# A change to a kernel

A Trainium2 kernel in raw Bass. Each change is traced through the code before it is run; then its result is given, and at the end why.

## The inputs

The reference program's inputs, by name, type and shape:

~~~text
x: float32 [32, 64, 512]
ctx_1024: float32 [32, 64, 128]
mask_SxS2_ff0: float32 [64, 64]
L0_attn_in_proj_w: float32 [18560, 512]
L0_attn_conv_w: float32 [10240, 1, 4]
L0_attn_conv_b: float32 [10240]
L0_attn_dt_bias: float32 [128]
L0_attn_A_log: float32 [128]
L0_attn_D: float32 [128]
L0_attn_norm_w: float32 [8192]
L0_attn_out_w: float32 [512, 8192]
L0_ffn_A: float32 [4, 16, 512]
L0_ffn_B: float32 [4, 512, 16]
L0_ffn_Wr: float32 [4, 512]
~~~

## The kernel

This version passes the check below. Parts that the changes do not touch are left out, as marked.

~~~python
import numpy as np
import concourse.bass as bass
from concourse import mybir
from contextlib import ExitStack
P = 128
NSEQ, SEQ, HID = 32, 64, 512
TOKENS = NSEQ * SEQ
KT = HID // P
HEADS, HDIM, NSTATE, GROUPS, TAPS = 128, 64, 128, 8, 4
INTER = HEADS * HDIM
HPG = HEADS // GROUPS
CPG = INTER // GROUPS // P
TB = 512
NTB = TOKENS // TB
SPB = TB // SEQ
QT = TB // P
HALF = TB // 2
NHALF = TOKENS // HALF
ITERS = NTB * GROUPS
UNITS = 2 + 2 * CPG
CONVS = 2 + CPG
PARAMS = 5 * CONVS + CPG
KV, REP, HD = 8, 4, 16
EXPERTS, RANK = 4, 16
# ... lines 25 to 44 stand in the diff
    outer = ExitStack()
    with outer:
        def alloc(stack):
            def sb(name, shape, dt=F32):
                return stack.enter_context(nc.sbuf_tensor(name, shape, dt))
            return sb
        def sem(name):
            return outer.enter_context(nc.semaphore(name))
        sb = alloc(outer)
        id_sb = sb("id_sb", [P, P])
        half_neg = sb("half_neg", [P, QT])
        ones = sb("ones", [P, 1])
        p_in = [outer.enter_context(nc.psum_tensor(f"p_in{b}", [P, 512], F32)) for b in range(2)]
        p_y = outer.enter_context(nc.psum_tensor("p_y", [P, 2, 512], F32))
        p_out = [outer.enter_context(nc.psum_tensor(f"p_out{b}", [P, 512], F32)) for b in range(QT)]
        p_tr, p_ex = p_out[2], p_out[3]
        main = ExitStack()
        sb = alloc(main)
        w_ring = sb("w_ring", [P, RING_W, 2, KT, P], F32R)
        o_ring = sb("o_ring", [P, RING_O, 2, HID], F32R)
        raw_w = sb("raw_w", [P, RAW_W, KT * P])
# ... lines 66 to 78 stand in the diff
        cv = sb("cv", [P, 2, TB])
        x_t = sb("x_t", [P, 2, TB])
        x_tok = sb("x_tok", [P, 2, QT, P])
        sg = sb("sg", [P, 2, TB])
        t_y = sb("t_y", [P, 2, TB])
        g_f = sb("g_f", [P, 2, TB])
        g_hi = sb("g_hi", [P, 2, TB], F32R)
        g_lo = sb("g_lo", [P, 2, TB], F32R)
        g_sq = sb("g_sq", [P, 2, TB])
        ss = sb("ss", [P, TB])
# ... lines 89 to 95 left out
        sb = alloc(pro)
# ... lines 97 to 105 left out
        dtraw = sb("dtraw", [P, TOKENS])
        d_e = sb("d_e", [P, TOKENS])
        d_s = sb("d_s", [P, TOKENS])
        cum = sb("cum", [P, TOKENS])
        dtbs = sb("dtbs", [P, 1])
        als = sb("als", [P, 1])
# ... lines 112 to 115 left out
        sb = alloc(post)
# ... lines 117 to 157 left out
        const_in = sem("const_in"); const_cp = sem("const_cp"); par_in = sem("par_in")
        xt_in = [sem("xt_in0"), sem("xt_in1")]
        var_done = sem("var_done"); rstd_done = sem("rstd_done"); xn_done = sem("xn_done")
        xtr_done = sem("xtr_done"); xh_done = sem("xh_done"); xl_done = sem("xl_done")
        dtp_done = sem("dtp_done"); dtr_done = sem("dtr_done")
# ... lines 163 to 169 stand in the diff
        o_st = [sem(f"o_st{s}") for s in range(RING_O)]; o_ld = [sem(f"o_ld{s}") for s in range(RING_O)]
        xn_in = [sem("xn_in0"), sem("xn_in1")]; e_in = [sem("e_in0"), sem("e_in1")]; acc_in = [sem("acc_in0"), sem("acc_in1")]
        acc_st = sem("acc_st"); acc_done = sem("acc_done")
# ... lines 173 to 179 stand in the diff
        out_done = sem("out_done"); ms_done = sem("ms_done"); msv_done = sem("msv_done"); rms_done = sem("rms_done")
        dve_own = sem("dve_own"); act_own = sem("act_own"); tap_own = sem("tap_own"); ln_own = sem("ln_own")
        cst_done = sem("cst_done"); hold = sem("hold"); dts_done = sem("dts_done")
        post_const = sem("post_const"); tile_in = [sem("tile_in0"), sem("tile_in1")]; x2_in = sem("x2_in"); x2_done = sem("x2_done"); x2s_own = sem("x2s_own")
        lnb_own = sem("lnb_own"); varb_done = sem("varb_done"); rstdb_done = sem("rstdb_done")
        qn_done = sem("qn_done"); qt_done = sem("qt_done"); qtc_done = sem("qtc_done"); ct_done = sem("ct_done"); ctc_done = sem("ctc_done")
        v2_done = sem("v2_done"); kbd_done = sem("kbd_done"); qk_done = sem("qk_done"); sc_done = sem("sc_done"); mx_done = sem("mx_done")
        sub_done = sem("sub_done"); pexp_done = sem("pexp_done"); pt_done = sem("pt_done"); ptc_done = sem("ptc_done")
        pv_done = sem("pv_done"); at_read = sem("at_read"); sm_own = sem("sm_own"); rs_own = sem("rs_own")
        fn_done = sem("fn_done"); ft_done = sem("ft_done"); ftc_done = sem("ftc_done"); midp_done = sem("midp_done"); mid_done = sem("mid_done")
# ... lines 190 to 193 left out
        def first(n):
            return isinstance(n, int) and n == 0
        def final(n):
            return isinstance(n, int) and n == ITERS - 1
        def iterations(eng, body):
            for tb in range(NTB):
# ... lines 200 to 202 left out
                body(tb, GROUPS - 1)
        def ahead(g, v):
            return (g, v) if v < UNITS else (g + 1, v - UNITS)
        def units_of(step):
            return (RING_W, RING_W + 1) if step < 0 else (RING_W + 2 + 2 * step, RING_W + 3 + 2 * step)
# ... lines 208 to 214 stand in the diff
            step(1, 1)
            with eng.Fori(0, (NTILE - 4) // 2) as m:
                step(2 * m + 2, 0)
                step(2 * m + 3, 1)
            for t in range(NTILE - 2, NTILE + 2):
                step(t, t % 2)
        def expert_tiles(eng, first_part, second_part, ahead=False):
# ... lines 222 to 230 left out
            for t in range(NTILE - 2, NTILE):
                second_part(t, t % 2)
        def at_step(t, back):
# ... lines 234 to 241 stand in the diff
            def load_x(i):
                for h in range(2):
                    sp.wait_ge(xn_done, 2 * i + h + 1)
                    sp.dma_start(xt[:, h, :], x[bass.ds((2 * i + h) * P, P), :]).then_inc(xt_in[h], 16)
# ... lines 246 to 290 left out
            for b in range(2):
                sp.dma_start(acb[:, b, :, :], x[b * TB:(b + 1) * TB, :].rearrange("(h p) d -> p h d", p=P)).then_inc(acc_in[b], 16)
            for k in range(RING_W):
# ... lines 294 to 320 stand in the diff
                n = number(tb, g)
                more = not final(n)
                first_g = isinstance(g, int) and g == 0
                if first_g and 0 < tb < NTB - 1:
                    sp.wait_ge(in_done, UNITS * GROUPS * tb)
                    load_tokens(tb + 1)
                if first_g and tb == 1:
                    for s in range(RING_W):
                        sp.wait_ge(w_st[s], 16 * (GROUPS * UNITS // RING_W))
                    for s in range(RING_O):
                        sp.wait_ge(o_st[s], 16 * (GROUPS * CPG // RING_O))
                if isinstance(g, int) and g == GROUPS - 1 and 0 < tb < NTB - 1:
# ... lines 333 to 342 stand in the diff
                        if tb == 0 and not gone:
                            split_unit(gv, k)
                        elif not (gone and tb == NTB - 1):
                            sp.wait_ge(in_done, UNITS * n + v - RING_W + 1)
                            if tb == 0:
                                sp.wait_ge(w_st[k % RING_W], 16 * (GROUPS * UNITS // RING_W))
                            load_weights(gv % GROUPS if isinstance(gv, int) else gv, k)
                    for w in outs_of(step):
                        go, c = (g, w) if w < CPG else (g + 1, w - CPG)
                        gone = go >= GROUPS if isinstance(go, int) else False
                        if tb == 0 and not gone:
                            split_out(go, c)
                        elif not (gone and tb == NTB - 1):
                            sp.wait_ge(out_done, CPG * n + w - RING_O + 1)
# ... lines 357 to 365 stand in the diff
                            .then_inc(acc_st, 16)
            for tb in range(2):
                load_tokens(tb)
            for blk in range(2):
                load_decay(0, 0, blk)
            iterations(sp, body)
            sp.wait_ge(acc_done, ITERS)
            sp.dma_start(ACC[(NTB - 1) * TB:NTB * TB, :].rearrange("(h p) d -> p h d", p=P), acb[:, (NTB - 1) % 2, :, :]) \
                .then_inc(acc_st, 16)
            sp.wait_ge(acc_st, 16 * NTB)
# ... lines 376 to 393 left out
            with sp.Fori(0, NTILE // 2) as m:
                for par in range(2):
                    sp.wait_ge(yo_done, 2 * m + par + 3)
                    sp.dma_start(out[bass.ds((2 * m + par) * P, P), :], yo[:, par, :]).then_inc(out_st[par], 16)
            for par in range(2):
                sp.wait_ge(out_st[par], 16 * (NTILE // 2 + 1))
        @block.tensor
# ... lines 401 to 407 stand in the diff
                    pe.wait_ge(xn_done, 2 * i + h + 3)
                    for k in range(KT):
                        ins = nc.tensor.transpose(p_in[h][:, k * P:(k + 1) * P], xnt[:, h, k * P:(k + 1) * P], id_sb[:, :])
                    ins.then_inc(xtr_done, 1)
                for h in range(2):
                    pe.wait_ge(xl_done, 2 * i + h + 1)
                    dst = p_out[h][:, 0:P]
                    j = 0
                    for wa_, xa in ((0, 0), (0, 1), (1, 0)):
                        for k in range(KT):
                            ins = mm(dst, wd[:, wa_, k, :], xln[:, h, xa, k, :], j == 0, j == 3 * KT - 1)
# ... lines 419 to 429 stand in the diff
                else:
                    pe.wait_ge(w_ld[k % RING_W], 16 * ((UNITS // RING_W) * (n - GROUPS) + k // RING_W + 1))
                c = (k - 2) // 2
                if k == 0:
                    pe.wait_ge(xn_in[tb % 2], 32 * (tb // 2 + 1))
                    if not first(n):
# ... lines 436 to 446 left out
                for w, a in ((0, 0), (0, 1), (1, 0)):
                    for kt in range(KT):
# ... lines 449 to 465 stand in the diff
                for q in range(QT):
                    for s in range(2):
                        ins = mm(p_y[s * SEQ:(s + 1) * SEQ, 0, q * SEQ:(q + 1) * SEQ], bv[:, s, q, :], cvw[:, s, q, :], True, True)
                ins.then_inc(cb_done, 1)
            def to_tokens(c, n):
                pe.wait_ge(silu_done, CONVS * n + 3 + c)
                pe.wait_ge(gate_done, CPG * n + c + 1)
                for q in range(QT):
# ... lines 474 to 490 stand in the diff
                        for s in range(2):
                            h = (2 * c + hl) % 8
# ... lines 493 to 499 stand in the diff
                    if tb == 0:
                        pe.wait_ge(olo_done, CPG * n + c + 1)
                    else:
                        pe.wait_ge(o_ld[c % RING_O], 16 * ((CPG // RING_O) * (n - GROUPS) + c // RING_O + 1))
# ... lines 504 to 506 left out
                for h in tiles:
                    tok = slice(h * P, (h + 1) * P)
                    for j, (ga, wo) in enumerate(((g_hi, 0), (g_hi, 1), (g_lo, 0))):
                        ins = mm(p_out[h][:, :], ga[:, c % 2, tok], o_ring[:, c % RING_O, wo, :], c == 0 and j == 0, c == CPG - 1 and j == 2)
                if tiles[-1] == QT - 1:
# ... lines 512 to 524 stand in the diff
                begun = not first(n)
                back = (tb - 1 if isinstance(g, int) and g == 0 else tb, n - 1)
# ... lines 527 to 540 stand in the diff
                if begun:
                    project(CPG - 1, *back, range(0, 2))
# ... lines 543 to 547 left out
                if begun:
                    project(CPG - 1, *back, range(2, QT))
                to_tokens(1, n)
                for k in range(2, CPG):
# ... lines 552 to 563 stand in the diff
            heads(CPG - 1, ITERS - 1)
            project(CPG - 2, NTB - 1, ITERS - 1)
            project(CPG - 1, NTB - 1, ITERS - 1)
            mean_squares(ITERS - 1)
            pe.wait_ge(acc_done, ITERS)
            pe.wait_ge(post_const, 16 * 7)
            def scores(t, par):
# ... lines 571 to 573 left out
                for r in range(REP):
                    bank = p_y[:, r, :] if r < 2 else p_out[r - 2][:, :]
                    for s in range(2):
                        rows = slice(s * SEQ, (s + 1) * SEQ)
                        ins = mm(bank[rows, :], q_t[:, par, r, rows], kbd[:, s, :, :], True, True)
                    ins.then_inc(qk_done, 1)
            def transposed(t, par):
                pe.wait_ge(qn_done, t + 1)
                pe.wait_ge(at_read, t + 1)
                for r in range(REP):
                    ins = nc.tensor.transpose(p_in[0][:, r * P:(r + 1) * P], qn[:, par, r * P:(r + 1) * P], id_sb[:, :])
# ... lines 585 to 589 left out
            def probs(t, par):
                pe.wait_ge(pexp_done, t + 1)
                for r in range(REP):
# ... lines 593 to 596 left out
                    for gp in range(KV // 2):
                        ins = nc.tensor.transpose(bank[:, gp * P:(gp + 1) * P], pv[:, gp * P:(gp + 1) * P], id_sb[:, :])
                    ins.then_inc(pt_done, 1)
            def values(t, par):
# ... lines 601 to 604 left out
                for r in range(REP):
                    for gp in range(KV // 2):
                        for s in range(2):
                            rows = slice(s * SEQ, (s + 1) * SEQ)
# ... lines 609 to 611 left out
            def experts_in(t):
# ... lines 613 to 615 left out
                for k in range(KT):
                    ins = nc.tensor.transpose(p_ex[:, k * P:(k + 1) * P], fn[:, k * P:(k + 1) * P], id_sb[:, :])
                ins.then_inc(ft_done, 1)
            def low_rank(t):
                pe.wait_ge(ftc_done, t + 1)
                for k in range(KT):
                    ins = mm(p_ex[:, 0:MIDW + EXPERTS], f_t[:, k, :], wa[:, k, :], k == 0, k == KT - 1)
                ins.then_inc(midp_done, 1)
            def step(t, par):
# ... lines 625 to 643 left out
            def delta(t, par):
                pe.wait_ge(mtc_done, t + 3)
                pe.wait_ge(yo_done, t + 1)
                mm(p_out[par][:, :], m_t[:, par, :], wb[:, :], True, True).then_inc(dl_done, 1)
            expert_tiles(pe, gated, delta)
        @block.scalar
        def _(act):
            def copy(dst, src, func=ACT.Copy, **kw):
                return nc.scalar.activation(dst, src, func, **kw)
            act.sem_inc(xst[0], 16)
            act.sem_inc(xst[1], 16)
            act.sem_inc(mid_done, 2)
# ... lines 656 to 662 stand in the diff
                    act.wait_ge(xtr_done, 2 * i + h + 1)
                    copy(xln[:, h, 0, :, :].rearrange("p k t -> p (k t)"), p_in[h][:, :]).then_inc(xh_done, 1)
                for h in range(2):
                    act.wait_ge(dtp_done, 2 * i + h + 1)
                    copy(dtraw[:, bass.ds((2 * i + h) * P, P)], p_out[h][:, 0:P], ACT.Identity,
                         bias=dtbs[:, :]).then_inc(dtr_done, 1)
            act.wait_ge(dtr_done, NTILE)
            copy(d_s[:, :], dtraw[:, :], ACT.Abs).then_inc(act_own, 1)
            act.wait_ge(act_own, 1)
            copy(d_e[:, :], d_s[:, :], ACT.Exp, scale=-1.0).then_inc(e_done, 1)
            copy(nega[:, 0:1], als[:, :], ACT.Exp).then_inc(e_done, 1)
            def split_w(g, k, busy=None):
# ... lines 675 to 678 left out
                copy(w_ring[:, k % RING_W, 0, :, :].rearrange("p k c -> p (k c)"), raw_w[:, k % RAW_W, :]).then_inc(whi_done, 1)
            def split_o(g, c, busy=None):
# ... lines 681 to 685 left out
                copy(o_ring[:, c % RING_O, 0, :], raw[:, 0:HID], scale=raw[:, HID:HID + 1]).then_inc(ohi_done, 1)
            for k in range(RING_W):
# ... lines 688 to 698 stand in the diff
                k = 2 * m - 2 if m >= 2 else m
                act.wait_ge(in_done, UNITS * n + k + 1)
                if m >= 2 or not first(n):
                    act.wait_ge(silu_done, CONVS * n + m - 1)
                copy(cv[:, m % 2, :], p_in[k % 2][:, :], ACT.Identity,
                     bias=cpar[:, 5 * m + 4:5 * m + 5], scale=cpar[:, 5 * m + 3:5 * m + 4]).then_inc(tap0_done, 1)
            def silu(m, n):
                act.wait_ge(conv_done, CONVS * n + m + 1)
                if m < 2:
                    if not first(n):
                        act.wait_ge(cb_done, n)
                    dst = (b_t, c_t)[m][:, :]
                else:
                    c = m - 2
                    if c >= 2 or not first(n):
                        act.wait_ge(yread, CPG * n + c - 1)
                    dst = x_t[:, c % 2, :]
                copy(dst, cv[:, m % 2, :], ACT.Silu).then_inc(silu_done, 1)
            def gate(c, n):
                act.wait_ge(in_done, UNITS * n + 3 + 2 * c + 1)
# ... lines 719 to 729 stand in the diff
                    act.wait_ge(out_done, CPG * n + c - 1)
                copy(g_hi[:, c % 2, :], g_f[:, c % 2, :]).then_inc(ghi_done, 1)
            def square(c, n):
                act.wait_ge(g_done, CPG * n + c + 1)
# ... lines 734 to 743 stand in the diff
                begun = not first(n)
                def refill(step):
                    if tb == 0:
                        for v in units_of(step):
                            gv, k = ahead(g, v)
                            if not (isinstance(gv, int) and gv >= GROUPS):
                                split_w(gv, k, UNITS * n + v - RING_W + 1)
                        for w in outs_of(step):
# ... lines 752 to 763 stand in the diff
                    square(CPG - 1, n - 1)
                silu(1, n)
# ... lines 766 to 770 left out
                for k in range(1, CPG):
                    tap0(2 + k, n)
# ... lines 773 to 782 stand in the diff
            g_high(CPG - 1, ITERS - 1)
            square(CPG - 1, ITERS - 1)
            act.wait_ge(rms_done, ITERS)
            def step(t, par):
                if at_step(t, 1):
                    act.wait_ge(sub_done, t)
                    prv = pr[:, 1 - par, :, :, :].rearrange("p r g t -> p (r g t)")
                    copy(prv, prv, ACT.Exp).then_inc(pexp_done, 1)
# ... lines 791 to 817 left out
        def _(dve):
# ... lines 819 to 824 left out
            def link(ins):
                own[0] += 1
                ins.then_inc(dve_own, 1)
# ... lines 828 to 836 stand in the diff
            with dve.Fori(0, NHALF) as i:
                for h in range(2):
# ... lines 839 to 845 left out
                    V.tensor_scalar(ve[:, h, :], mv[:, h, 1:2], 1e-5, None, ALU.add).then_inc(var_done, 1)
# ... lines 847 to 871 left out
            link(V.tensor_scalar(dtraw[:, :], dtraw[:, :], 0.0, None, ALU.max))
            link(V.scalar_tensor_tensor(d_s[:, :], cum[:, :], 2.0, dtraw[:, :], ALU.mult, ALU.add))
            V.tensor_scalar(d_s[:, :], d_s[:, :], 0.0, None, ALU.max).then_inc(dtf_done, 1)
            dve.wait_ge(dtf_done, 1)
            link(V.tensor_scalar(nega[:, 1:2], nega[:, 0:1], -1.0, None, ALU.mult))
# ... lines 877 to 891 stand in the diff
                V.tensor_copy(dpar[:, :], par_all[:, bass.ds(g, 1), 5 * CONVS:PARAMS].rearrange("p a k -> p (a k)")).then_inc(dpar_done, 1)
            def steps(tb, g):
                V.tensor_copy(dts[:, :, :], dtk[:, tb * QT:(tb + 1) * QT, bass.ds(g * HPG, HPG)]).then_inc(dts_done, 1)
            def conv(m, n):
                k = 2 * m - 2 if m >= 2 else m
                acc = cv[:, m % 2, :].rearrange("p (a i) -> p a i", i=SEQ)
                src = p_in[k % 2][:, :].rearrange("p (a i) -> p a i", i=SEQ)
                dve.wait_ge(tap0_done, CONVS * n + m + 1)
                for t in range(1, TAPS):
                    if t > 1:
                        dve.wait_ge(tap_own, 2 * (CONVS * n + m) + t - 1)
                    ins = V.scalar_tensor_tensor(acc[:, :, t:SEQ], src[:, :, 0:SEQ - t], cpar[:, 5 * m + 3 - t:5 * m + 4 - t],
                                                 acc[:, :, t:SEQ], ALU.mult, ALU.add)
# ... lines 905 to 915 stand in the diff
                                p_in[1][:, :].rearrange("p (q h d) -> p q h d", q=QT, h=2),
                                dts[:, :, 2 * c:2 * c + 2].unsqueeze(3).broadcast_to([P, QT, 2, HDIM]), ALU.mult) \
                    .then_inc(xtok_done, 1)
            def skipped(c, n):
                dve.wait_ge(y_done, CPG * n + c + 1)
                for s in range(2):
                    by_seq = "p (q s i) -> p s q i"
                    ins = V.scalar_tensor_tensor(t_y[:, c % 2, :].rearrange(by_seq, q=QT, s=2)[:, s],
# ... lines 924 to 936 left out
            def accumulate(tb, n):
# ... lines 938 to 940 left out
                for h in range(QT):
                    ins = V.scalar_tensor_tensor(acb[:, tb % 2, h, :], p_out[h][:, :], rms[:, h:h + 1], acb[:, tb % 2, h, :], ALU.mult, ALU.add)
                ins.then_inc(acc_done, 1)
            parameters(0)
            def body(tb, g):
                n = number(tb, g)
                begun = not first(n)
                back = (tb - 1 if isinstance(g, int) and g == 0 else tb, n - 1)
                def refill_o(step):
                    if tb == 0:
                        for w in outs_of(step):
                            go, c = (g, w) if w < CPG else (g + 1, w - CPG)
                            if not (isinstance(go, int) and go >= GROUPS):
                                o_low(go, c)
                if begun:
                    skipped(CPG - 1, n - 1)
                dve.wait_ge(par_done, n + 1)
                conv(0, n)
                if begun:
                    gated(CPG - 1, n - 1)
                    dve.wait_ge(xtok_done, CPG * n)
                skips(g, n)
                steps(tb, g)
                conv(1, n)
# ... lines 965 to 974 stand in the diff
                dve.wait_ge(dpar_done, n + 1)
                for k in range(1, CPG):
# ... lines 977 to 987 stand in the diff
            iterations(dve, body)
            skipped(CPG - 1, ITERS - 1)
            gated(CPG - 1, ITERS - 1)
            variance(ITERS - 1)
            accumulate(NTB - 1, ITERS - 1)
            dve.wait_ge(post_const, 16 * 7)
            def statistics(src, k):
                V.bn_stats(st6b[:, :], src).then_inc(lnb_own, 1)
# ... lines 996 to 1000 left out
            def normalised(dst, src, k, by_rep=False):
                dve.wait_ge(rstdb_done, k + 1)
                if by_rep:
                    dst = dst.rearrange("p (r g d) -> p r g d", g=KV, r=REP)
                    src = src.rearrange("p (g r d) -> p r g d", g=KV, r=REP)
# ... lines 1006 to 1011 left out
            def step(t, par):
# ... lines 1013 to 1090 left out
        def _(pool):
            T = nc.gpsimd.tensor_tensor
# ... lines 1093 to 1108 left out
            def sum_squares(c, n):
                if c == 1:
                    if not first(n):
                        pool.wait_ge(ms_done, n)
                    a = g_sq[:, 0, :]
                else:
                    pool.wait_ge(ss_done, SUMS * n + c - 1)
                    a = ss[:, :]
                pool.wait_ge(sq_done, CPG * n + c + 1)
                T(ss[:, :], a, g_sq[:, c % 2, :], ALU.add).then_inc(ss_done, 1)
# ... lines 1119 to 1124 stand in the diff
                def refill(step):
                    if tb == 0:
                        for v in units_of(step):
                            gv, k = ahead(g, v)
                            if not (isinstance(gv, int) and gv >= GROUPS):
# ... lines 1130 to 1146 stand in the diff
            def inverse_std(k):
                pool.wait_ge(varb_done, k + 1)
                T(rsb[:, :], veb[:, :], half_neg[:, 0:1], ALU.pow).then_inc(rstdb_done, 1)
            def step(t, par):
# ... lines 1151 to 1173 left out
def kernel(**inputs):
# ... lines 1175 to 1182 left out
    def unit_rows(m, g, name):
# ... lines 1184 to 1188 left out
        src = xx if name[0] == "X" else gate
# ... lines 1190 to 1200 left out
    owt = a["L0_attn_out_w"].T.reshape(GROUPS, CPG, P, HID)
    nw = a["L0_attn_norm_w"].reshape(GROUPS, CPG, P, 1)
    owt = c2(np.concatenate([owt, nw], axis=3))
    ffa = np.concatenate([a["L0_ffn_A"].reshape(MIDW, HID), a["L0_ffn_Wr"]]).T
    ffa = c2(ffa.reshape(KT, P, MIDW + EXPERTS).transpose(1, 0, 2))
# ... lines 1206 to 1219 stand in the diff
    c_eq = c2(np.broadcast_to((e[None, :] < e[:, None]).astype(f).reshape(1, -1), (P, EXPERTS * EXPERTS)))
    ctx = a["ctx_1024"].reshape(TOKENS, P)
    arrays = {
        "x": c2(a["x"].reshape(TOKENS, HID)), "ctxv": c2(ctx), "amask": c2(a["mask_SxS2_ff0"]),
# ... lines 1224 to 1230 stand in the diff
    aps["out"] = nc.dram_tensor("out", (TOKENS, HID), mybir.dt.float32, kind="ExternalOutput").ap()
    decoder_kernel(nc, **aps)
    res = run_bass_kernel_spmd(nc, [arrays], core_ids=[0])
    return res.results[0]["out"].reshape(NSEQ, SEQ, HID)
~~~

## The check

Each version is built for the chip and then run in the instruction-level simulator with its race detector on. The run must end, and the outputs must be finite and agree with the reference within bounds. A version can fail by a data race, a semaphore race, a deadlock, NaN or inf, wrong values, a read of memory that it has not written, or a refusal by the build. The simulator fills memory that was never written with NaN and refuses most reads of bytes that still belong to an earlier tile. The race detector takes semaphore waits and drains, with what follows from them, as order. Queue order serves between TensorE's matmuls and transposes, except in the row-tile case below; on another engine it does not order a compute instruction's write after an earlier compute instruction's read, whatever the distance. It also counts as data races, when nothing orders them, two engines on one PSUM bank and 32-partition quadrant, reads included; two matmuls from different row tiles of one tiling mode into one bank and quadrant; and two Pool instructions in which different Q7 cores both read or both write the same 16 partitions, the cores being counted from each operand's start partition. A wait on an engine's compute instruction covers its earlier compute instructions. Most reads of SBUF or PSUM bytes last written under another tensor's name are refused, padding included.

## Change 1, to the kernel above

~~~diff
--- before.py
+++ after.py
@@ -25,20 +25,18 @@
 LORA_SCALE = 16.0 / 16.0 ** 0.5
 MIDW = EXPERTS * RANK
 NTILE = TOKENS // P
-CUM_STORES = 2 * (1 + NTB)
-BIG = 1e30
+CUM_STORES = 2 * NTB
 ORDER = ["B", "C"] + [f"{kind}{c}" for c in range(CPG) for kind in "XG"]
 CONV_ORDER = [u for u in ORDER if u[0] != "G"]
 RAW_W, RAW_O = 3, 4
 RING_W, RING_O = 6, 4
-SUMS = CPG - 2
+SUMS = CPG - 1
 def decoder_kernel(nc, x, ctxv, amask, wt, wdt, owt, params, dtb, alog, ffa, ffb,
-                   ident, c_est, c_emv, c_bd, c_v2, c_eq, out):
+                   ident, c_mask, c_bd, c_v2, c_eq, out):
     F32, F32R = mybir.dt.float32, mybir.dt.float32r
     ACT, ALU, AX = mybir.ActivationFunctionType, mybir.AluOpType, mybir.AxisListType
     XN = nc.dram_tensor("xn_scr", [NHALF, P, 2 * KT * HALF], F32, kind="Internal").ap()
-    CUMT = nc.dram_tensor("cumt_scr", [2, HEADS, TOKENS], F32, kind="Internal").ap()
-    CUMR = nc.dram_tensor("cumr_scr", [NTB, 2, QT, 2, HEADS, SEQ], F32, kind="Internal").ap()
+    CUM = nc.dram_tensor("cum_scr", [NTB, 2, HEADS, QT, SEQ], F32, kind="Internal").ap()
     ACC = nc.dram_tensor("acc_scr", [TOKENS, HID], F32, kind="Internal").ap()
     WS = nc.dram_tensor("ws_scr", [GROUPS, UNITS, P, 2 * KT * P], F32, kind="Internal").ap()
     OWS = nc.dram_tensor("ows_scr", [GROUPS, CPG, P, 2 * HID], F32, kind="Internal").ap()
@@ -66,13 +64,13 @@
         raw_o = sb("raw_o", [P, RAW_O, HID + 1])
         par_all = sb("par_all", [P, GROUPS, PARAMS])
         dtk = sb("dtk", [P, NTILE, HEADS])
-        e_st = sb("e_st", [P, 2, TB], F32R)
-        e_mv = sb("e_mv", [P, 2, 512], F32R)
+        cumk = sb("cumk", [P, NTILE, HEADS])
+        cmask = sb("cmask", [P, SEQ])
         acb = sb("acb", [P, 2, QT, HID])
         loop = ExitStack()
         sb = alloc(loop)
         xnb = [sb(f"xnb{b}", [P, 2, KT, TB], F32R) for b in range(2)]
-        decay = sb("decay", [P, 2, QT, 512])
+        decay = sb("decay", [P, 2, 8, QT, SEQ])
         cbt = sb("cbt", [P, QT, SEQ])
         b_t = sb("b_t", [P, TB])
         c_t = sb("c_t", [P, TB])
@@ -163,7 +161,7 @@
         xst = [sem("xst0"), sem("xst1")]
         wd_in = sem("wd_in"); wdh_done = sem("wdh_done"); wdl_done = sem("wdl_done")
         e_done = sem("e_done"); dtf_done = sem("dtf_done"); dtt_done = sem("dtt_done"); dtk_done = sem("dtk_done")
-        cum_done = sem("cum_done"); cum_st = sem("cum_st")
+        cumt_done = sem("cumt_done"); cum_done = sem("cum_done"); cum_st = sem("cum_st")
         raww_in = [sem(f"raww_in{s}") for s in range(RAW_W)]; whi_done = sem("whi_done"); wlo_done = sem("wlo_done")
         rawo_in = [sem(f"rawo_in{s}") for s in range(RAW_O)]; ohi_done = sem("ohi_done"); olo_done = sem("olo_done")
         w_st = [sem(f"w_st{s}") for s in range(RING_W)]; w_ld = [sem(f"w_ld{s}") for s in range(RING_W)]
@@ -173,7 +171,7 @@
         par_done = sem("par_done"); dpar_done = sem("dpar_done")
         in_done = sem("in_done"); tap0_done = sem("tap0_done"); conv_done = sem("conv_done")
         silu_done = sem("silu_done"); gate_done = sem("gate_done")
-        ex_done = sem("ex_done"); exp_done = sem("exp_done"); cb_done = sem("cb_done"); cbt_done = sem("cbt_done")
+        dif_done = sem("dif_done"); exp_done = sem("exp_done"); cb_done = sem("cb_done"); cbt_done = sem("cbt_done")
         s_done = sem("s_done"); tr_done = sem("tr_done"); xtok_done = sem("xtok_done")
         y_done = sem("y_done"); yread = sem("yread"); g_done = sem("g_done")
         sq_done = sem("sq_done"); ghi_done = sem("ghi_done"); glo_done = sem("glo_done"); ss_done = sem("ss_done")
@@ -208,7 +206,6 @@
         def outs_of(step):
             return {6: (CPG,), 7: (CPG + 1,)}.get(step, (step + 2,) if 0 <= step < CPG - 2 else ())
         block = outer.enter_context(nc.Block())
-        EST, EMV = 2 * TB, 2 * 512
         def pipelined(eng, step):
             step(-1, 1)
             step(0, 0)
@@ -234,8 +231,7 @@
             return not isinstance(t, int) or 0 <= t - back < NTILE
         @block.sync
         def _(sp):
-            for dst, src in ((id_sb[:, :], ident), (dtbs[:, :], dtb), (als[:, :], alog),
-                             (cum[:, 0:EST], c_est), (d_e[:, 0:EMV], c_emv)):
+            for dst, src in ((id_sb[:, :], ident), (dtbs[:, :], dtb), (als[:, :], alog), (cmask[:, :], c_mask)):
                 sp.dma_start(dst, src).then_inc(const_in, 16)
             sp.dma_start(raw_d[:, :], wdt).then_inc(wd_in, 16)
             xn_tiles = XN.rearrange("b p (a h t) -> b h p a t", a=2 * KT, h=2)
@@ -294,27 +290,25 @@
                 split_unit(0, k)
             for c in range(2):
                 split_out(0, c)
-            cumr_w = CUMR.rearrange("b a q s h i -> a b h (q s) i")
             sp.wait_ge(cum_done, 1)
-            for a, part in enumerate((d_e, dtraw)):
-                sp.dma_start(CUMT[a], part[:, :]).then_inc(cum_st, 16)
-                for b in range(NTB):
-                    sp.dma_start(cumr_w[a, b], part[:, b * TB:(b + 1) * TB].rearrange("p (r i) -> p r i", r=SPB)).then_inc(cum_st, 16)
+            for b in range(NTB):
+                for s in range(2):
+                    sp.dma_start(CUM[b, s], cum[:, b * TB:(b + 1) * TB].rearrange("p (q s i) -> p s q i", q=QT, s=2)[:, s]) \
+                        .then_inc(cum_st, 16)
             sp.wait_ge(cum_st, 16 * CUM_STORES)
             for h in range(2):
                 sp.wait_ge(xst[h], 16 * (NHALF + 1))
-            sp.wait_ge(dtk_done, NTILE)
+            sp.wait_ge(dtk_done, 2 * NTB)
             def load_tokens(tb):
                 for h in range(2):
                     sp.dma_start(xnb[tb % 2][:, :, :, h * HALF:(h + 1) * HALF].rearrange("p a k t -> p (a k) t").bitcast(F32),
                                  XN[2 * tb + h].rearrange("p (a t) -> p a t", t=HALF)).then_inc(xn_in[tb % 2], 16)
             def load_decay(tb, g, blk):
                 hd = bass.ds(g * HPG + blk * 8, 8)
-                for a in range(2):
-                    sp.dma_start(e_st[8 * a:8 * a + 8, blk, :].bitcast(F32), CUMT[a, hd, tb * TB:(tb + 1) * TB]) \
+                for s in range(2):
+                    sp.dma_start(decay[s * SEQ:(s + 1) * SEQ, blk, :, :, :].rearrange("p h q i -> p (h q i)"),
+                                 CUM[tb, s, hd, :, :].rearrange("h q i -> (h q i)").unsqueeze(0).broadcast_to([SEQ, 8 * QT * SEQ])) \
                         .then_inc(e_in[blk], 16)
-                sp.dma_start(e_mv[16:32, blk, :].bitcast(F32).rearrange("r (h i) -> r h i", h=8),
-                             CUMR[tb].rearrange("a q s h i -> (a q s) h i")[:, hd, :]).then_inc(e_in[blk], 16)
             def following(tb, g):
                 return (tb + 1, 0) if isinstance(g, int) and g == GROUPS - 1 else (tb, g + 1)
             def body(tb, g):
@@ -333,10 +327,13 @@
                     sp.wait_ge(acc_st, 16 * tb)
                     sp.dma_start(acb[:, (tb + 1) % 2, :, :], x[(tb + 1) * TB:(tb + 2) * TB, :].rearrange("(h p) d -> p h d", p=P)) \
                         .then_inc(acc_in[(tb + 1) % 2], 16)
-                if more:
-                    sp.wait_ge(ex_done, 4 * n + 2)
-                    load_decay(*following(tb, g), 0)
+                if not first(n):
+                    sp.wait_ge(y_done, CPG * n)
+                    load_decay(tb, g, 1)
                 for step in range(-1, CPG):
+                    if step == 4 and more:
+                        sp.wait_ge(y_done, CPG * n + 4)
+                        load_decay(*following(tb, g), 0)
                     for v in units_of(step):
                         gv, k = ahead(g, v)
                         gone = gv >= GROUPS if isinstance(gv, int) else False
@@ -357,9 +354,6 @@
                             if tb == 0:
                                 sp.wait_ge(o_st[c % RING_O], 16 * (GROUPS * CPG // RING_O))
                             load_out(go % GROUPS if isinstance(go, int) else go, c)
-                    if step == 3 and more:
-                        sp.wait_ge(ex_done, 4 * n + 4)
-                        load_decay(*following(tb, g), 1)
                     if step == 3 and first_g and tb > 0:
                         sp.wait_ge(acc_done, n)
                         sp.dma_start(ACC[(tb - 1) * TB:tb * TB, :].rearrange("(h p) d -> p h d", p=P), acb[:, (tb - 1) % 2, :, :]) \
@@ -401,7 +395,7 @@
         def _(pe):
             def mm(o, l, r, first, last):
                 return nc.tensor.matmul(o, lhsT=l, rhs=r, start=first, stop=last)
-            pe.wait_ge(const_in, 16 * 5)
+            pe.wait_ge(const_in, 16 * 4)
             pe.wait_ge(wdl_done, 1)
             with pe.Fori(0, NHALF) as i:
                 for h in range(2):
@@ -419,11 +413,20 @@
                             j += 1
                     ins.then_inc(dtp_done, 1)
             pe.wait_ge(dtf_done, 1)
-            for t in range(NTILE):
-                if t >= 2:
-                    pe.wait_ge(dtk_done, t - 1)
-                nc.tensor.transpose(p_in[t % 2][:, 0:P], d_s[:, t * P:(t + 1) * P], id_sb[:, :]).then_inc(dtt_done, 1)
-            pe.wait_ge(dtk_done, NTILE)
+            for b in range(NTB):
+                if b >= 2:
+                    pe.wait_ge(dtk_done, b - 1)
+                for q in range(QT):
+                    t = b * QT + q
+                    ins = nc.tensor.transpose(p_in[b % 2][:, q * P:(q + 1) * P], d_s[:, t * P:(t + 1) * P], id_sb[:, :])
+                ins.then_inc(dtt_done, 1)
+            pe.wait_ge(cum_done, 1)
+            for b in range(NTB):
+                for q in range(QT):
+                    t = b * QT + q
+                    ins = nc.tensor.transpose(p_out[b][:, q * P:(q + 1) * P], cum[:, t * P:(t + 1) * P], id_sb[:, :])
+                ins.then_inc(cumt_done, 1)
+            pe.wait_ge(dtk_done, 2 * NTB)
             def unit(k, tb, g, n):
                 if tb == 0:
                     pe.wait_ge(wlo_done, UNITS * n + k + 1)
@@ -449,17 +452,9 @@
                         ins = mm(p_in[k % 2][:, :], w_ring[:, k % RING_W, w, kt, :], xnb[tb % 2][:, a, kt, :], j == 0, j == 3 * KT - 1)
                         j += 1
                 ins.then_inc(in_done, 1)
-            def decay_pair(blk, p, n):
-                pe.wait_ge(e_in[blk], 48 * (n + 1))
-                for j in range(2):
-                    q = 2 * p + j
-                    ins = mm(p_y[:, j, :], e_st[:, blk, q * P:(q + 1) * P], e_mv[:, blk, :], True, True)
-                ins.then_inc(ex_done, 1)
             def state_products(n):
                 pe.wait_ge(silu_done, CONVS * n + 2)
-                if first(n):
-                    pe.wait_ge(exp_done, 2)
-                else:
+                if not first(n):
                     pe.wait_ge(yread, CPG * n)
                 bv = b_t[:, :].rearrange("p (q s j) -> p s q j", s=2, q=QT)
                 cvw = c_t[:, :].rearrange("p (q s j) -> p s q j", s=2, q=QT)
@@ -474,17 +469,13 @@
                     ins = nc.tensor.transpose(p_in[1][:, q * P:(q + 1) * P], x_t[:, c % 2, q * P:(q + 1) * P], id_sb[:, :])
                 ins.then_inc(tr_done, 1)
             def heads(c, n):
-                pe.wait_ge(s_done, 4 * n + (2 if c < CPG // 2 else 4))
+                pe.wait_ge(s_done, 2 * n + (1 if c < CPG // 2 else 2))
                 pe.wait_ge(xtok_done, CPG * n + c + 1)
                 if c == 0:
                     if not first(n):
                         pe.wait_ge(msv_done, n)
                 else:
                     pe.wait_ge(yread, CPG * n + c)
-                if c in (2, 3):
-                    pe.wait_ge(exp_done, 4 * n + c + 1)
-                if c in (5, 6) and not final(n):
-                    pe.wait_ge(exp_done, 4 * n + c)
                 pe.sem_inc(hold, 1)
                 for q in range(QT):
                     for hl in range(2):
@@ -493,7 +484,7 @@
                             rows = slice(s * SEQ, (s + 1) * SEQ)
                             ins = mm(p_y[hl * SEQ:(hl + 1) * SEQ, s, q * SEQ:(q + 1) * SEQ],
                                      x_tok[rows, c % 2, q, hl * SEQ:(hl + 1) * SEQ],
-                                     decay[rows, c // 4, q, h * SEQ:(h + 1) * SEQ], True, True)
+                                     decay[rows, c // 4, h, q, :], True, True)
                 ins.then_inc(y_done, 1)
             def project(c, tb, n, tiles=range(QT)):
                 if tiles[0] == 0:
@@ -512,13 +503,11 @@
                     ins.then_inc(out_done, 1)
             def mean_squares(n):
                 pe.wait_ge(ss_done, SUMS * (n + 1))
-                pe.wait_ge(sq_done, CPG * (n + 1))
                 pe.wait_ge(yread, CPG * (n + 1))
                 pe.sem_inc(hold, 1)
                 for h in range(QT):
                     tok = slice(h * P, (h + 1) * P)
-                    mm(p_y[:, 1, h:h + 1], ss[:, tok], ones[:, :], True, False)
-                    ins = mm(p_y[:, 1, h:h + 1], g_sq[:, (CPG - 1) % 2, tok], ones[:, :], False, True)
+                    ins = mm(p_y[:, 1, h:h + 1], ss[:, tok], ones[:, :], True, True)
                 ins.then_inc(ms_done, 1)
             def body(tb, g):
                 n = number(tb, g)
@@ -527,14 +516,9 @@
                 unit(0, tb, g, n)
                 if begun:
                     heads(CPG - 1, n - 1)
-                else:
-                    decay_pair(0, 0, 0)
                 unit(1, tb, g, n)
                 if begun:
                     project(CPG - 2, *back)
-                else:
-                    pe.wait_ge(exp_done, 1)
-                    decay_pair(0, 1, 0)
                 unit(2, tb, g, n)
                 unit(3, tb, g, n)
                 state_products(n)
@@ -552,12 +536,6 @@
                     unit(2 + 2 * k, tb, g, n)
                     heads(k - 1, n)
                     unit(3 + 2 * k, tb, g, n)
-                    if k in (2, 3):
-                        pe.wait_ge(yread, CPG * n + k)
-                        decay_pair(1, k - 2, n)
-                    if k in (5, 6) and not final(n):
-                        pe.wait_ge(yread, CPG * n + k)
-                        decay_pair(0, k - 5, n + 1)
                     project(k - 2, tb, n)
                     to_tokens(k, n)
             iterations(pe, body)
@@ -656,7 +634,7 @@
             act.sem_inc(mtc_done, 2)
             act.wait_ge(wd_in, 16)
             copy(wd[:, 0, :, :].rearrange("p k c -> p (k c)"), raw_d[:, :]).then_inc(wdh_done, 1)
-            act.wait_ge(const_in, 16 * 5)
+            act.wait_ge(const_in, 16 * 4)
             with act.Fori(0, NHALF) as i:
                 for h in range(2):
                     act.wait_ge(xst[h], 16 * (i + 1))
@@ -688,11 +666,14 @@
                 split_w(0, k)
             for c in range(2):
                 split_o(0, c)
-            for t in range(NTILE):
-                act.wait_ge(dtt_done, t + 1)
-                copy(dtk[:, t, :], p_in[t % 2][:, 0:P]).then_inc(dtk_done, 1)
+            for b in range(NTB):
+                act.wait_ge(dtt_done, b + 1)
+                copy(dtk[:, b * QT:(b + 1) * QT, :].rearrange("p q h -> p (q h)"), p_in[b % 2][:, :]).then_inc(dtk_done, 1)
+            for b in range(NTB):
+                act.wait_ge(cumt_done, b + 1)
+                copy(cumk[:, b * QT:(b + 1) * QT, :].rearrange("p q h -> p (q h)"), p_out[b][:, :]).then_inc(dtk_done, 1)
             act.wait_ge(cum_st, 16 * CUM_STORES)
-            act.wait_ge(dtk_done, NTILE)
+            act.wait_ge(dtk_done, 2 * NTB)
             def tap0(m, n):
                 if m == 0:
                     act.wait_ge(par_done, n + 1)
@@ -719,11 +700,10 @@
                 if c >= 2 or not first(n):
                     act.wait_ge(g_done, CPG * n + c - 1)
                 copy(sg[:, c % 2, :], p_in[1][:, :], ACT.Silu).then_inc(gate_done, 1)
-            def exp(e, blk, p, used):
-                act.wait_ge(ex_done, e + 1)
-                if used is not None:
-                    act.wait_ge(y_done, used)
-                copy(decay[:, blk, 2 * p:2 * p + 2, :], p_y[:, :, :], ACT.Exp).then_inc(exp_done, 1)
+            def exp(blk, n):
+                act.wait_ge(dif_done, 2 * n + blk + 1)
+                dv = decay[:, blk, :, :, :].rearrange("p h q i -> p (h q i)")
+                copy(dv, dv, ACT.Exp).then_inc(exp_done, 1)
             def g_high(c, n):
                 act.wait_ge(g_done, CPG * n + c + 1)
                 if c >= 2 or not first(n):
@@ -734,10 +714,7 @@
                 if c >= 2:
                     act.wait_ge(ss_done, SUMS * n + max(c - 2, 1))
                 elif not first(n):
-                    if c == 0:
-                        act.wait_ge(ss_done, SUMS * n)
-                    else:
-                        act.wait_ge(ms_done, n)
+                    act.wait_ge(ss_done, SUMS * n - 1 + c)
                 copy(g_sq[:, c % 2, :], g_f[:, c % 2, :], ACT.Square).then_inc(sq_done, 1)
             def body(tb, g):
                 n = number(tb, g)
@@ -752,12 +729,10 @@
                             go, c = (g, w) if w < CPG else (g + 1, w - CPG)
                             if not (isinstance(go, int) and go >= GROUPS):
                                 split_o(go, c, CPG * n + w - RING_O + 1 if w >= RING_O or begun else None)
+                if not begun:
+                    exp(0, n)
                 tap0(0, n)
-                if not begun:
-                    exp(0, 0, 0, None)
                 tap0(1, n)
-                if not begun:
-                    exp(1, 0, 1, None)
                 silu(0, n)
                 if begun:
                     g_high(CPG - 1, n - 1)
@@ -773,10 +748,10 @@
                     gate(k, n)
                     silu(2 + k, n)
                     g_high(k - 1, n)
-                    if k in (2, 3):
-                        exp(4 * n + k, 1, k - 2, CPG * n if begun else None)
-                    if k in (5, 6) and not final(n):
-                        exp(4 * n + k - 1, 0, k - 5, CPG * n + 4)
+                    if k == 2:
+                        exp(1, n)
+                    if k == 6 and not final(n):
+                        exp(0, n + 1)
                     square(k - 1, n)
                     refill(k)
             iterations(act, body)
@@ -828,9 +803,7 @@
                 dve.wait_ge(dve_own, own[0])
             V.memset(half_neg[:, :], -0.5).then_inc(cst_done, 1)
             V.memset(ones[:, :], 1.0).then_inc(cst_done, 1)
-            dve.wait_ge(const_in, 16 * 5)
-            V.tensor_copy(e_st[:, :, :].rearrange("p b t -> p (b t)"), cum[:, 0:EST]).then_inc(cst_done, 1)
-            V.tensor_copy(e_mv[:, :, :].rearrange("p q t -> p (q t)"), d_e[:, 0:EMV]).then_inc(cst_done, 1)
+            dve.wait_ge(const_in, 16 * 4)
             dve.wait_ge(wdh_done, 1)
             V.tensor_tensor(wd[:, 1, :, :].rearrange("p k c -> p (k c)"), raw_d[:, :],
                             wd[:, 0, :, :].rearrange("p k c -> p (k c)").bitcast(F32), ALU.subtract).then_inc(wdl_done, 1)
@@ -877,15 +850,12 @@
             link(V.tensor_scalar(dtraw[:, :], d_s[:, :], nega[:, 1:2], None, ALU.mult))
             link(V.memset(d_e[:, :], 1.0))
             link(V.memset(d_e[:, :].rearrange("p (s i) -> p s i", i=SEQ)[:, :, 0:1], 0.0))
-            link(V.tensor_tensor_scan(cum[:, :], d_e[:, :], dtraw[:, :], 0.0, ALU.mult, ALU.add))
-            hi = d_e[:, :].bitcast(F32R)
-            link(V.tensor_copy(hi, cum[:, :]))
-            V.tensor_tensor(dtraw[:, :].bitcast(F32R), cum[:, :], d_e[:, :], ALU.subtract).then_inc(cum_done, 1)
+            V.tensor_tensor_scan(cum[:, :], d_e[:, :], dtraw[:, :], 0.0, ALU.mult, ALU.add).then_inc(cum_done, 1)
             for c in range(2):
                 o_low(0, c)
             dve.wait_ge(par_in, 16)
             dve.wait_ge(cum_st, 16 * CUM_STORES)
-            dve.wait_ge(dtk_done, NTILE)
+            dve.wait_ge(dtk_done, 2 * NTB)
             def parameters(g):
                 V.tensor_copy(cpar[:, :], par_all[:, bass.ds(g, 1), 0:5 * CONVS].rearrange("p a k -> p (a k)")).then_inc(par_done, 1)
             def skips(g, n):
@@ -905,11 +875,14 @@
                     ins.then_inc(tap_own if t < TAPS - 1 else conv_done, 1)
             def products(n):
                 dve.wait_ge(cb_done, n + 1)
-                V.tensor_copy(cbt[:, :, :].rearrange("p q i -> p (q i)"), p_y[:, 0, 0:QT * SEQ]).then_inc(cbt_done, 1)
-            def decayed(e, blk, p):
-                dve.wait_ge(exp_done, e + 1)
-                dv = decay[:, blk, 2 * p:2 * p + 2, :].rearrange("p q (h i) -> p q h i", h=8)
-                V.tensor_tensor(dv, dv, cbt[:, 2 * p:2 * p + 2, :].unsqueeze(2).broadcast_to([P, 2, 8, SEQ]), ALU.mult).then_inc(s_done, 1)
+                V.tensor_tensor(cbt[:, :, :], p_y[:, 0, 0:QT * SEQ].rearrange("p (q i) -> p q i", q=QT),
+                                cmask[:, :].unsqueeze(1).broadcast_to([P, QT, SEQ]), ALU.mult).then_inc(cbt_done, 1)
+            def decayed(blk, n):
+                dve.wait_ge(exp_done, 2 * n + blk + 1)
+                for q in range(QT):
+                    dv = decay[:, blk, :, q, :]
+                    ins = V.scalar_tensor_tensor(dv, dv, 1.0, cbt[:, q, :].unsqueeze(1).broadcast_to([P, 8, SEQ]), ALU.min, ALU.mult)
+                ins.then_inc(s_done, 1)
             def x_tokens(c, n):
                 dve.wait_ge(tr_done, CPG * n + c + 1)
                 V.tensor_tensor(x_tok[:, c % 2, :, :].rearrange("p q (h d) -> p q h d", h=2),
@@ -965,10 +938,9 @@
                 conv(2, n)
                 products(n)
                 dve.wait_ge(cbt_done, n + 1)
-                decayed(4 * n, 0, 0)
+                decayed(0, n)
                 if begun:
                     variance(n - 1)
-                decayed(4 * n + 1, 0, 1)
                 dve.wait_ge(dts_done, n + 1)
                 x_tokens(0, n)
                 refill_o(0)
@@ -977,11 +949,11 @@
                     skipped(k - 1, n)
                     conv(2 + k, n)
                     gated(k - 1, n)
+                    if k == 3:
+                        decayed(1, n)
                     x_tokens(k, n)
                     if k == 1 and begun:
                         accumulate(*back)
-                    if k in (2, 3):
-                        decayed(4 * n + k, 1, k - 2)
                     refill_o(k)
                 if not final(n):
                     parameters((g + 1) % GROUPS if isinstance(g, int) else g + 1)
@@ -1119,6 +1091,11 @@
             def inverse_rms(n):
                 pool.wait_ge(msv_done, n + 1)
                 T(rms[:, :], msv[:, :], half_neg[:, :], ALU.pow).then_inc(rms_done, 1)
+            def differences(tb, g, blk, n):
+                pool.wait_ge(e_in[blk], 32 * (n + 1))
+                last = cumk[:, tb * QT:(tb + 1) * QT, bass.ds(g * HPG + blk * 8, 8)].rearrange("p q h -> p h q")
+                T(decay[:, blk, :, :, :], decay[:, blk, :, :, :], last.unsqueeze(3).broadcast_to([P, 8, QT, SEQ]), ALU.subtract) \
+                    .then_inc(dif_done, 1)
             def body(tb, g):
                 n = number(tb, g)
                 begun = not first(n)
@@ -1130,17 +1107,26 @@
                                 w_low(gv, k)
                 if begun:
                     g_low(CPG - 1, n - 1)
+                    sum_squares(CPG - 1, n - 1)
+                else:
+                    differences(tb, g, 0, n)
                 refill(-1)
                 if begun:
                     inverse_rms(n - 1)
                 for k in range(1, CPG):
                     refill(k - 1)
                     g_low(k - 1, n)
-                    if 1 <= k - 1 < CPG - 1:
+                    if k >= 2:
                         sum_squares(k - 1, n)
+                    if k == 1:
+                        differences(tb, g, 1, n)
+                    if k == 5 and not final(n):
+                        nb, ng = (tb + 1, 0) if isinstance(g, int) and g == GROUPS - 1 else (tb, g + 1)
+                        differences(nb, ng, 0, n + 1)
                 refill(CPG - 1)
             iterations(pool, body)
             g_low(CPG - 1, ITERS - 1)
+            sum_squares(CPG - 1, ITERS - 1)
             inverse_rms(ITERS - 1)
             pool.wait_ge(acc_done, ITERS)
             pool.wait_ge(post_const, 16 * 7)
@@ -1206,14 +1192,7 @@
     ffb = c2(a["L0_ffn_B"].transpose(0, 2, 1).reshape(MIDW, HID))
     f = np.float32
     r = np.arange(P)
-    tok = np.arange(TB)
-    c_est = np.zeros((P, 2, TB), f)
-    for row in range(2 * SPB):
-        c_est[16 + row] = (tok // SEQ == row % SPB)
-    c_est[SEQ:] = (r[SEQ:, None, None] - SEQ == tok % SEQ)
-    c_emv = np.zeros((P, 2, 8, SEQ), f)
-    c_emv[0:16] = np.where(r[0:16, None, None, None] % 8 == np.arange(8)[:, None], -1, 0)
-    c_emv[SEQ:] = np.where(r[SEQ:, None, None, None] - SEQ > np.arange(SEQ), -BIG, 0)
+    c_mask = (r[:, None] % SEQ <= np.arange(SEQ)).astype(f)
     c_bd = (r[:, None] // HD == np.arange(KV)).astype(f)
     c_v2 = (r[:, None] // SEQ == (r // HD) % 2).astype(f)
     e = np.arange(EXPERTS)
@@ -1224,7 +1203,7 @@
         "wt": wt, "wdt": wdt, "owt": owt, "params": params,
         "dtb": c2(a["L0_attn_dt_bias"][:, None]), "alog": c2(a["L0_attn_A_log"][:, None]),
         "ffa": ffa, "ffb": ffb, "ident": np.eye(P, dtype=f),
-        "c_est": c_est.reshape(P, -1), "c_emv": c_emv.reshape(P, -1), "c_bd": c_bd, "c_v2": c_v2, "c_eq": c_eq,
+        "c_mask": c_mask, "c_bd": c_bd, "c_v2": c_v2, "c_eq": c_eq,
     }
     nc = bacc.Bacc("TRN2", target_bir_lowering=False, num_devices=1)
     aps = {n: nc.dram_tensor(n, v.shape, mybir.dt.from_np(v.dtype), kind="ExternalInput").ap() for n, v in arrays.items()}
~~~

### Trace

1. The hunks in order.
- Constants: `CUM_STORES = 2 * NTB` (8), `SUMS = CPG - 1` (7), BIG dropped, `CUM` replaces CUMT and CUMR.
- SBUF: e_st and e_mv out, cumk and cmask in, decay reshaped to [P, 2, 8, QT, SEQ].
- Semaphores: ex_done out, cumt_done and dif_done in.
- SP: four const_in loads, eight cum stores, broadcast loads into decay, new load points.
- PE: grouped d_s transposes, new cum transposes into p_out, decay_pair removed, heads and mean_squares waits changed.
- ACT: grouped copies into dtk and cumk, one in-place exp per block, new square waits.
- DVE: two cst_done increments fewer, scan increments cum_done, masked products, clamped decayed.
- Pool: differences added, sum_squares extended to c = 7.
- Host: c_mask.

2. Sizes. CPG = 8192/8/128 = 8, UNITS = 18, NTB = 4, QT = 4. Removed e_st and e_mv are 4096 B each per partition; cumk is 16·128·4 = 8192 B and cmask 256 B. decay stays 2·8·4·64·4 = 16384 B. Growth is 256 B; the full total cannot be formed from the printed lines.

3. Constants. The loop issues ident, dtb, alog and c_mask on const_in, and PE, ACT and DVE wait for 16·4 in place of 16·5. cst_done now reaches 2, for half_neg and ones. Its waits are in lines left out; if one asked for 4 it would hang, but the remaining consumers need only those two memsets. This stays a small unknown.

4. Prologue transposes. Is a bank rewritten too early? For d_s, b = 2 writes p_in[0] after `dtk_done` 1 and b = 3 writes p_in[1] after 2, which are ACT's copies of b = 0 and 1. The cum transposes write p_out[0..3], one bank each, once, after `cum_done`. Their earlier reads of p_out[0] and p_out[1] by ACT precede dtf_done, through dtr_done. ACT increments dtk_done 4 + 4 = 8, and PE, ACT, DVE and SP wait for `2 * NTB` = 8. Closed.

5. Does cum survive until read? SP stores it and waits `16 * CUM_STORES` = 128 (4·2 stores). PE reads end before cumt_done, hence before dtk_done 8. SP waits for both before load_tokens and load_decay, so overlaying prologue memory is ordered for those loads. ACT and DVE wait for both too. Pool's first touch of decay waits on e_in, issued behind those SP waits. cumk reaches Pool by the same chain. The scan follows `link(...)` on d_e and dtraw, so its inputs are complete.

6. Shapes. The store source is `p (q s i) -> p s q i` at s, [128, 4, 64], matching CUM[b, s]. The load merges contiguous 8·4·64 = 2048 values and broadcasts them to 64 partitions, once per s; together they fill all 128 partitions of one decay block, so no byte stays unwritten. Partition s·64+j holds cum_i; cumk holds cum at token (s, j) of tile q. The difference is cum_i − cum_j, and cmask keeps j ≤ i. heads reads `decay[rows, c // 4, h, q, :]` with h = (2c+hl) % 8, the same head order.

7. Is the Pool operand legal? Three free dims 8, 4, 64, both inputs in SBUF, starting at partition 0 with the output; each core keeps its own 16 partitions. The decayed operands are [P, 8, 64], both SBUF from partition 0. products has one PSUM input and cmask in SBUF, allowed by the Trainium skill's PSUM page (at most one PSUM tensor input).

8. Unmasked exponent. For i < j the difference is positive, so exp may grow, up to inf on strong decay. Then does inf·0 give NaN? `dv, 1.0, cbt..., ALU.min, ALU.mult` takes min first: inf becomes 1, and 1·0 = 0. For i ≥ j the value is at most 1, apart from rounding, and both cum copies are the same fp32 values. An intermediate inf would matter only if the check looks at decay itself; the size of A·dt is input data not shown.

9. Reload of decay. Block 0: at step 4 SP waits `CPG * n + 4`, the end of heads(3, n), the last block-0 reader. Block 1: at body start SP waits `CPG * n`, the end of heads(7, n−1). heads waited on s_done, which follows DVE, ACT and Pool on the block. e_in grows 32 per load: n = 0 gives 32, n = 1 gives 64, with the next load issued only after the former wait passed. Closed.

10. Counters. Pool order is (0,0), (1,0), (0,1), (1,1)..., with dif_done 1, 2, 3, 4. ACT waits 2n+blk+1 in the same order: start of n = 0, k = 2, k = 6. DVE waits the same for exp_done; s_done is 2n+1 and 2n+2, as heads asks. At n = 31 the block-0 prefetch is skipped on SP, Pool and ACT alike through final(n).

11. Deadlock? SP at body start waits for heads(7, n−1), which PE runs after unit(0, n). Units 0..5 of n are loaded in body n−1 (units_of(7) gives 22, 23, that is k = 4, 5), so unit 0 proceeds. At step 4 SP has issued up to unit 15; heads(3, n) comes after unit 10. Output tiles are issued up to c = 5, enough for projects up to 1 before it. Pool's differences(1, n) at k = 1 needs g_low(0), fed by ACT at k = 1, while ACT's exp(1, n) is at k = 2. Pool's differences(0, n+1) at k = 5 follows g_low(4), fed by ACT k = 5; ACT waits at k = 6. No cycle.

12. cbt: DVE reads it in decayed(1, n) and rewrites it in products(n+1). Does only queue order stand between? products waits `cb_done` n+2, and PE had passed heads(4..7, n), which waited s_done 2n+2. Ordered.

13. p_y without decay products. state_products(n) waits yread CPG·n for n > 0; at n = 0 nothing printed used p_y. heads(0) overwrites bank 0 after s_done 2n+1, and decayed(0) follows the `cbt_done` wait, so the products read has ended. Heads c ≥ 1 waits yread CPG·n + c. The two row tiles s write different banks p_y[.., s, ..].

14. Squares. sum 7 of n−1 runs at the start of Pool body n, so mean_squares(n−1) finds ss_done 7n and all eight squares in ss. square(0, n) overwrites c = 6's slot after 7n−1; square(1, n) overwrites c = 7's after 7n; c = 2 after 7n+1; c = 7 after 7n+5, which is sum 5. sum 1 waits ms_done n before rewriting ss. PE no longer reads g_sq, so the dropped ms_done and sq_done waits are not needed. Sum 7 sits before refill(-1) and inverse_rms, so mean_squares cannot wait behind them; the last iteration adds sum 7 before inverse_rms. Four single matmuls start and stop each, into separate columns.

15. Weighing. No fault follows from the printed lines. The riskiest new access is the DMA reload of decay in place, closed by `sp.wait_ge(y_done, CPG * n + 4)` and `sp.wait_ge(y_done, CPG * n)`. What is left is the intermediate inf, clamped by the min, the hidden cst_done wait, and 256 B of space. The forecast is a pass.

Verdict before the run: it passes the check (chance of passing: 80 in 100).

### Result

The version produced NaN or inf.

~~~text
NonfiniteError: dt.float32@decay_set:[[4096, 128], [1, 2048]]_acted has 112937 nonfinite elements, 43.08204650878906%
~~~

## Trying a fix

Step 8 found this fault. In `exp`, `dv` is the acted decay block of 128·2048 = 262144 elements; 112937 nonfinite is 43.08 percent, below the masked share of 63/128 where j > i. The later `ALU.min` cannot protect the Exp output, so its input needs bounding.

~~~diff
--- before.py
+++ after.py
@@ -704,5 +704,7 @@
                 act.wait_ge(dif_done, 2 * n + blk + 1)
                 dv = decay[:, blk, :, :, :].rearrange("p h q i -> p (h q i)")
-                copy(dv, dv, ACT.Exp).then_inc(exp_done, 1)
+                copy(dv, dv, ACT.Abs).then_inc(exp_done, 1)
+                act.wait_ge(exp_done, 2 * (2 * n + blk) + 1)
+                copy(dv, dv, ACT.Exp, scale=-1.0).then_inc(exp_done, 1)
             def g_high(c, n):
                 act.wait_ge(g_done, CPG * n + c + 1)
@@ -879,5 +881,5 @@
                                 cmask[:, :].unsqueeze(1).broadcast_to([P, QT, SEQ]), ALU.mult).then_inc(cbt_done, 1)
             def decayed(blk, n):
-                dve.wait_ge(exp_done, 2 * n + blk + 1)
+                dve.wait_ge(exp_done, 2 * (2 * n + blk + 1))
                 for q in range(QT):
                     dv = decay[:, blk, :, q, :]
~~~

Kept differences are at most zero, so exp(-|x|) leaves them unchanged; masked ones become finite and `cbt` zeroes them. Abs and Exp with scale -1.0 already serve the prologue. The new risk is the doubled count: each block adds two, ACT waits for the odd value and DVE for the even one, and no other printed wait uses `exp_done`. No space is added. A fault hidden behind the first exp remains possible, but a pass is likely. Chance of passing: 86 in 100.

The patched version passed the check.

The run confirms that a finite exponential in the masked cells satisfies the check; it was not made on a chip. The patch removes the inf at its source and keeps the change; by the code's arithmetic the blocks after `decayed` hold zero in the masked cells with and without it. It costs a second ACT pass over each block, with a wait on its own count, and leaves the min with 1.0 in `decayed` redundant. By the code's arithmetic a min with 0.0, ordered by waits between `differences` and `exp`, should also serve.

## Why change 1 failed

The deciding rule is that values on the way must be finite too. It comes from the message, which names an intermediate tensor; the check's list says "NaN or inf" without limiting it to the outputs. Before the change, `-BIG` was added to the masked cells ahead of the exponential. By the code's arithmetic min(inf, 1)·0 = 0, so only the checker objects; the failing version was not run on a chip.

The trace in hindsight. Step 8 reached the exact place, then set it aside with "An intermediate inf would matter only if the check looks at decay itself". Step 15 counted the same inf among the leftovers as "clamped by the min", and forecast a pass.

The size of the decay was treated as unknown input data. That was a reason to ask what bounds the exponent, and no printed line does: `ALU.min` with 1.0 caps the value only after the exponential. Over up to 63 steps, an average of about 1.4 per step passes 88, where fp32 overflows. The input values are not printed, so overflow was an open risk that reading alone could not prove.

Steps 9 and 10, on the reload of decay and the order of its counters, hold. The hidden `cst_done` wait of step 3 was not a fault: the patched version leaves those lines unchanged and passes.

To carry over. When a mask is moved from before an exponential to after it, bound the exponent in the masked cells, unless the data are known to keep it below overflow. A later min or multiply by zero does not help where the check refuses an inf on the way.
